# A change to a kernel

A Trainium2 kernel in Tile. Each change is traced through the code before it is run; then its result is given, and at the end why.

## The inputs

The reference program's inputs, by name, type and shape:

~~~text
x: float32 [2, 1024, 256]
ctx_1024: float32 [2, 77, 256]
mask_Bx1xSxS2_bk1: bool [2, 1, 1024, 77]
mask_Bx1xSxS2_ik1: int32 [2, 1, 1024, 77]
mask_BxSxS2_ik1: int32 [2, 1024, 77]
mask_BxS2_bf1: bool [2, 77]
L0_xattn_Wq: float32 [256, 256]
L0_xattn_bq: float32 [256]
L0_xattn_Wk: float32 [256, 256]
L0_xattn_bk: float32 [256]
L0_xattn_Wv: float32 [256, 256]
L0_xattn_bv: float32 [256]
L0_xattn_Wo: float32 [256, 256]
L0_xattn_bo: float32 [256]
L0_ffn_gate_w: float32 [8, 256]
L0_ffn_gate_b: float32 [8]
L0_ffn_expert_w: float32 [8, 256, 256]
L0_ffn_expert_b: float32 [8, 256]
L1_xattn_wq: float32 [256, 256]
L1_xattn_wk: float32 [256, 256]
L1_xattn_wv: float32 [256, 256]
L1_xattn_wo: float32 [256, 256]
L1_xattn_bo: float32 [256]
L1_ffn_rhs: float32 [256, 256]
L2_xattn_gamma: float32 [256]
L2_xattn_beta: float32 [256]
L2_ffn_gate_weight: float32 [8, 256]
L2_ffn_e_score_correction_bias: float32 [8]
L2_ffn_gate_proj: float32 [8, 128, 256]
L2_ffn_up_proj: float32 [8, 128, 256]
L2_ffn_down_proj: float32 [8, 256, 128]
L3_xattn_Wq: float32 [256, 1024]
L3_xattn_Wk: float32 [256, 256]
L3_xattn_Wv: float32 [256, 256]
L3_xattn_Wo: float32 [1024, 256]
L3_xattn_rel_pos_bias: float32 [16, 768]
L3_ffn_router_w: float32 [256, 8]
L3_ffn_router_b: float32 [8]
L3_ffn_w1: float32 [8, 256, 1024]
L3_ffn_b1: float32 [8, 1024]
L3_ffn_w2: float32 [8, 1024, 256]
L3_ffn_b2: float32 [8, 256]
L3_ffn_ow1: float32 [256, 1024]
L3_ffn_ob1: float32 [1024]
L3_ffn_ow2: float32 [1024, 256]
L3_ffn_ob2: float32 [256]
~~~

## The kernel

This version passes the check below. Parts that the changes do not touch are left out, as marked.

~~~python
from contextlib import ExitStack
import concourse.bass as bass
import concourse.tile as tile
from concourse import bass_isa, mybir
from concourse._compat import with_exitstack
F32 = mybir.dt.float32
BF16 = mybir.dt.bfloat16
U8 = mybir.dt.uint8
I32 = mybir.dt.int32
U32 = mybir.dt.uint32
AF = mybir.ActivationFunctionType
ALU = mybir.AluOpType
AX = mybir.AxisListType
PSUM = bass.MemoryType.PSUM
DRAM = bass.MemoryType.DRAM
P = 128
D = 256
KC = D // P
NB, S = 2, 1024
NT = NB * S
G, J = 4, 4
GT = P * J
L = 77
H = 16
HD = 16
E = 8
CAP = 320
HID = 1024
INTER = 128
RELW = S + L - 1
MAXREL = 768
EPS = 1e-5
MASKED = -1e30
MAGIC = 12582912.0
C_ID, C_TRI, C_BLK16, C_BLK64, C_EYE8, C_LT8, C_LT4, C_E320, C_TRASH, C_HEAD, C_END = (
    0, 128, 256, 264, 266, 330, 394, 410, 418, 434, 474
)
NCH = -(-8 * L // P)
@with_exitstack
def tile_layers(ctx: ExitStack, tc: tile.TileContext, a: dict, out: bass.AP):
    nc = tc.nc
    cp = ctx.enter_context(tc.tile_pool(name="const", bufs=1))
    xp = ctx.enter_context(tc.tile_pool(name="xs", bufs=1))
    wp = ctx.enter_context(tc.tile_pool(name="w", bufs=6))
    work = ctx.enter_context(tc.tile_pool(name="work", bufs=2))
    st = ctx.enter_context(tc.tile_pool(name="st", bufs=3))
    ps1 = ctx.enter_context(tc.tile_pool(name="ps1", bufs=1, space=PSUM))
    pst = ctx.enter_context(tc.tile_pool(name="pst", bufs=2, space=PSUM))
    psr = ctx.enter_context(tc.tile_pool(name="psr", bufs=1, space=PSUM))
    dp = ctx.enter_context(tc.tile_pool(name="dram", bufs=1, space=DRAM))
    ps2 = ctx.enter_context(tc.tile_pool(name="ps2", bufs=2, space=PSUM))
    def pbig(name):
        return ps2.tile([P, 2, 512], F32, tag="p2", name=name)
    turn = [0]
    def pone(name):
        turn[0] += 1
        pool, tag = ((ps1, "p1"), (pst, "pt"))[turn[0] % 2]
        return pool.tile([P, 512], F32, tag=tag, name=name)
    def pmid(name):
        return ps1.tile([P, 512], F32, tag="p1", name=name)
    def pside(name):
        return psr.tile([P, 512], F32, tag="pr", name=name)
    def pturn(name):
        return pst.tile([P, 512], F32, tag="pt", name=name)
    cst = cp.tile([P, C_END], F32, name="cst")
    nc.sync.dma_start(cst, a["consts"])
    ident = cst[:, C_ID : C_ID + P]
    xs = []
    for g in range(G):
        xg = xp.tile([P, J, D], F32, name=f"x{g}")
# ... lines 71 to 75 left out
    ctxT = cp.tile([P, KC, NB, L], F32, name="ctxT")
    nc.sync.dma_start(ctxT, a["ctxT"].rearrange("(c p) b k -> p c b k", p=P))
    ctxn = cp.tile([L, NB, D], F32, name="ctxn")
    nc.sync.dma_start(ctxn, a["ctxn"].rearrange("b k d -> k b d"))
    neghalf = cp.tile([P, J], F32, name="neghalf")
    nc.gpsimd.memset(neghalf, -0.5)
    identb = cp.tile([P, P], BF16, name="identb")
    nc.vector.tensor_copy(identb, ident)
    ones = cp.tile([P, P], F32, name="ones")
    nc.gpsimd.memset(ones, 1.0)
    def rowvec(name, n=D, parts=P):
        t = cp.tile([parts, n], F32, name=f"r_{name}")
        nc.sync.dma_start(t, a[name].partition_broadcast(parts))
        return t
    def weight(shape, name):
        return wp.tile(shape, F32, tag="w", name=name)
    def load_square(dst, name):
        nc.sync.dma_start(dst, a[name].rearrange("(c p) n -> p c n", p=P))
    def layernorm(x, out_tile, name, apply=nc.vector):
        stats = st.tile([P, J, 6], F32, tag="bns", name=f"bns_{name}")
        mv = st.tile([P, J, 2], F32, tag="mv", name=f"mv_{name}")
        rstd = st.tile([P, J], F32, tag="rstd", name=f"rstd_{name}")
        for j in range(J):
            nc.vector.bn_stats(stats[:, j, :], x[:, j, :])
            nc.vector.bn_aggr(mv[:, j, :], stats[:, j, :])
        nc.gpsimd.tensor_scalar(rstd, mv[:, :, 1], EPS, None, ALU.add)
        nc.gpsimd.tensor_tensor(rstd, rstd, neghalf, ALU.pow)
        for j in range(J):
            apply.tensor_scalar(
                out_tile[:, j, :], x[:, j, :], mv[:, j, 0:1], rstd[:, j : j + 1],
                ALU.subtract, ALU.mult,
            )
    def normed(g, name, transposed=True, apply=nc.vector):
        xn = work.tile([P, J, D], F32, tag="xn", name=f"xn_{name}")
        layernorm(xs[g], xn, name, apply)
        if not transposed:
            return xn, None
        xnT = work.tile([P, KC, GT], F32, tag="xnT", name=f"xnT_{name}")
        pt = pbig(f"pxnT_{name}")
        for c in range(KC):
            for j in range(J):
                nc.tensor.transpose(
                    pt[:, c, j * P : (j + 1) * P], xn[:, j, c * P : (c + 1) * P], ident
                )
            if c == 0:
                nc.scalar.copy(xnT[:, c, :], pt[:, c, :])
            else:
                nc.vector.tensor_copy(xnT[:, c, :], pt[:, c, :])
        return xn, xnT
    def small_logits(xnT, w, name):
        pl = pone(f"pl_{name}")[:, : J * E].rearrange("p (j e) -> p j e", e=E)
        for j in range(J):
            for kc in range(KC):
                nc.tensor.matmul(
                    pl[:, j, :], xnT[:, kc, j * P : (j + 1) * P], w[:, kc, :],
                    start=(kc == 0), stop=(kc == KC - 1),
                )
        return pl
    def top_mask(v, n, k, name):
        lt = cst[:, C_LT8 : C_LT8 + 64] if n == 8 else cst[:, C_LT4 : C_LT4 + 16]
        lt = lt.rearrange("p (e i) -> p e i", i=n).unsqueeze(1).to_broadcast([P, J, n, n])
        other = v.unsqueeze(2).to_broadcast([P, J, n, n])
        this = v.unsqueeze(3).to_broadcast([P, J, n, n])
        gt = st.tile([P, J, n, n], F32, tag="tm_gt", name=f"gt_{name}")
        eq = st.tile([P, J, n, n], F32, tag="tm_eq", name=f"eq_{name}")
        rank = st.tile([P, J, n], F32, tag="tm_rank", name=f"rank_{name}")
        for j in range(J):
            nc.vector.tensor_tensor(gt[:, j], other[:, j], this[:, j], ALU.is_gt)
            nc.vector.tensor_tensor(eq[:, j], other[:, j], this[:, j], ALU.is_equal)
            nc.vector.tensor_tensor(eq[:, j], eq[:, j], lt[:, j], ALU.mult)
        nc.vector.tensor_tensor(gt, gt, eq, ALU.add)
        nc.vector.tensor_reduce(rank, gt, AX.X, ALU.add)
        m = st.tile([P, J, n], F32, tag="tm_m", name=f"m_{name}")
        nc.vector.tensor_scalar(m, rank, float(k), None, ALU.is_lt)
        return m
    def bc(v, n):
        return v.unsqueeze(len(v.shape)).to_broadcast([*v.shape, n])
    def load_mask(pool, name):
        t = pool.tile([P, G, J * L], a[name].dtype, name=name)
        nc.sync.dma_start(t, a[name].rearrange("(g p j) k -> p g (j k)", p=P, j=J))
        return t
    def mask_bias(mb, mask, op, value=MASKED):
        for g in range(G):
            nc.vector.tensor_scalar(mb[:, g], mask[:, g], 0.0, value, op, ALU.mult)
        return mb.rearrange("p g (j k) -> p g j k", k=L)
    def pipelined(n, *stages):
        for step in range(n + len(stages) - 1):
            for k, stage in enumerate(stages):
                if 0 <= step - k < n:
                    stage(step - k)
    def softmax16(s, scale, name):
        mx = st.tile([P, H], F32, tag="mx", name=f"mx_{name}")
        nc.vector.tensor_reduce(mx, s, AX.X, ALU.max)
        nc.gpsimd.tensor_tensor(s, s, bc(mx, L), ALU.subtract)
        nc.scalar.activation(s, s, AF.Exp, scale=scale)
        sm = st.tile([P, H], F32, tag="sm", name=f"sm_{name}")
        nc.vector.tensor_reduce(sm, s, AX.X, ALU.add)
        nc.vector.reciprocal(sm, sm)
        nc.gpsimd.tensor_tensor(s, s, bc(sm, L), ALU.mult)
    def transposed4(s, pool, name, n):
        pt = pone(f"pPT_{name}")[:L, :]
        for i in range(4):
            nc.tensor.transpose(pt[:, i * P : (i + 1) * P], s[:, i, :], ident)
        t = pool.tile([L, 4, P], F32, tag="PT", name=f"PT_{name}")
        tf = t.rearrange("k i q -> k (i q)")
        if n % 2 == 0:
            nc.scalar.copy(tf, pt)
        else:
            nc.vector.tensor_copy(tf, pt)
        return t
    def wide(m):
        return min(P, 8 * L - m * P)
    def attention(lay, wnames, bo, mb, bq=None, bk=None, bv=None):
# ... lines 189 to 193 left out
        if bq is not None:
            bcol = cp.tile([P, 2, KC], F32, name=f"bcol_{lay}")
# ... lines 196 to 199 left out
        with tc.tile_pool(name=f"at_{lay}", bufs=2) as ap:
            kblk, vblk = [], []
            for b in range(NB):
# ... lines 203 to 209 left out
                kT = ap.tile([P, KC, L], F32, tag="kT", name=f"kT_{lay}{b}")
# ... lines 211 to 217 left out
                kb = ap.tile([P, KC, E, L], F32, tag="kblk", name=f"kblk_{lay}{b}")
# ... lines 219 to 229 left out
                v = ap.tile([L, D], F32, tag="v", name=f"v_{lay}{b}")
# ... lines 231 to 234 left out
                vd = dp.tile([H * L, HD], F32, name=f"vd_{lay}{b}")
# ... lines 236 to 238 left out
                vr = ap.tile([P, 2, NCH, HD], F32, tag="vr", name=f"vr_{lay}{b}")
# ... lines 240 to 248 left out
                vb = ap.tile([P, 2, NCH, 8, HD], F32, tag="vblk", name=f"vblk_{lay}{b}")
# ... lines 250 to 258 left out
            def tokens(g):
                xns[g] = normed(g, f"{lay}{g}", False, nc.vector)[0]
                nc.gpsimd.tensor_tensor(
                    xs[g], xs[g], bo_r.unsqueeze(1).to_broadcast([P, J, D]), ALU.add
                )
            def turned(g):
                xn = xns.pop(g)
                xnTs[g] = xnT = work.tile([P, KC, GT], F32, tag="xnT", name=f"xnT_{lay}{g}")
# ... lines 267 to 276 left out
            def queries(g):
                xnT = xnTs.pop(g)
                qT = ap.tile([P, KC, GT], F32, tag="qT", name=f"qT_{lay}{g}")
# ... lines 280 to 293 left out
            def scores(it):
                g, j = divmod(it, J)
                n = f"{lay}{g}{j}"
                s = ap.tile([P, 2, 8, L], F32, tag="s", name=f"s_{n}", bufs=5)
                for c in range(KC):
# ... lines 299 to 313 left out
                    for i in range(2):
                        sv = sc[:, i].rearrange("p (h k) -> p h k", k=L)
                        mx = st.tile([P, 4], F32, tag="mxc", name=f"mx_{n}{c}{i}", bufs=6)
# ... lines 317 to 322 left out
                    sm = st.tile([P, 8], F32, tag="smc", name=f"sm_{n}{c}", bufs=4)
# ... lines 324 to 327 left out
            def values(it):
# ... lines 329 to 334 left out
                for c in range(KC):
                    t = ap.tile([P, NCH, 2 * P], F32, tag="PT", name=f"PT_{n}{c}")
# ... lines 337 to 358 left out
                cT = ap.tile([P, KC, 2 * P], F32, tag="cT", name=f"cT_{n}")
# ... lines 360 to 371 left out
            def ahead(it):
                g, j = divmod(it, J)
                if g + 1 < G and j < 3:
                    (tokens, turned, queries)[j](g + 1)
            pipelined(G * J, ahead, scores, lambda it: None, lambda it: None, values)
    def layer0_attention():
        attention(
            "a0", ["L0_xattn_Wq", "L0_xattn_Wk", "L0_xattn_Wv", "L0_xattn_Wo"], "L0_xattn_bo",
            mask_bias(mb0, mask0, ALU.not_equal, -MASKED), "L0_xattn_bq", "L0_xattn_bk", "L0_xattn_bv",
        )
    def layer0_ffn():
# ... lines 383 to 392 left out
        gw = cp.tile([P, KC, E], F32, name="gw0")
        nc.sync.dma_start(gw, a["gate0T"].rearrange("(c p) e -> p c e", p=P))
        gb = rowvec("L0_ffn_gate_b", E)
        eb = cp.tile([E, D], F32, name="eb0")
        nc.sync.dma_start(eb, a["L0_ffn_expert_b"])
        for g in range(G):
# ... lines 399 to 401 left out
            lg = st.tile([P, J, E], F32, tag="lg", name=f"lg_{n}")
# ... lines 403 to 406 left out
            mx = st.tile([P, J], F32, tag="gmx", name=f"gmx_{n}")
# ... lines 408 to 413 left out
            gate = st.tile([P, J, E], F32, tag="gate", name=f"gate_{n}")
# ... lines 415 to 418 left out
            gT = st.tile([E, J, P], F32, tag="gT", name=f"gT_{n}", bufs=2)
# ... lines 420 to 439 left out
    def layer1_attention():
        attention(
            "a1", ["L1_xattn_wq", "L1_xattn_wk", "L1_xattn_wv", "L1_xattn_wo"], "L1_xattn_bo",
            mask_bias(mb1, mask1, ALU.is_equal, -MASKED),
        )
    def quantize(dst, src, rs, tmp, vector_scale):
        if vector_scale:
            nc.vector.tensor_tensor(tmp, src, rs, ALU.mult)
            nc.vector.tensor_scalar(tmp, tmp, 127.0, -127.0, ALU.min, ALU.max)
            nc.vector.tensor_scalar(tmp, tmp, MAGIC, None, ALU.add)
        else:
            nc.vector.tensor_scalar(tmp, src, rs, 127.0, ALU.mult, ALU.min)
            nc.vector.tensor_scalar(tmp, tmp, -127.0, MAGIC, ALU.max, ALU.add)
        nc.vector.tensor_scalar(dst, tmp, MAGIC, None, ALU.subtract)
    def layer1_ffn():
        with tc.tile_pool(name="q8", bufs=2) as qp:
            rw = weight([P, KC, D], "rhs")
            load_square(rw, "L1_ffn_rhs")
            am = qp.tile([P, KC, D], F32, name="rhs_am", bufs=1)
# ... lines 459 to 462 left out
            rsc = qp.tile([P, D], F32, name="rhs_scale", bufs=1)
            nc.vector.tensor_tensor(rsc, am[:, 0, :], am[:, 1, :], ALU.max)
            nc.vector.tensor_scalar(rsc, rsc, 1e-12, 1.0 / 127.0, ALU.max, ALU.mult)
            rrs = qp.tile([P, D], F32, name="rhs_rs", bufs=1)
            nc.vector.reciprocal(rrs, rsc)
            rq = qp.tile([P, KC, D], BF16, name="rhs_q", bufs=1)
# ... lines 469 to 471 left out
            for g in range(G):
                n = f"f1{g}"
                xn, _ = normed(g, n, transposed=False)
                lsc = st.tile([P, J], F32, tag="lsc", name=f"lsc_{n}")
                lrs = st.tile([P, J], F32, tag="lrs", name=f"lrs_{n}")
# ... lines 477 to 479 left out
                lq = qp.tile([P, J, D], BF16, tag="lq", name=f"lq_{n}")
                for j in range(J):
                    quantize(lq[:, j, :], xn[:, j, :], lrs[:, j : j + 1], xn[:, j, :], False)
                lqT = qp.tile([P, KC, J, P], BF16, tag="lqT", name=f"lqT_{n}")
                for c in range(KC):
                    pt = pst.tile([P, J, P], BF16, tag="pt", name=f"plq_{n}{c}")
# ... lines 486 to 488 left out
                for j in range(J):
# ... lines 490 to 496 left out
                    y = qp.tile([P, D], F32, tag="y8", name=f"y8_{n}{j}")
# ... lines 498 to 501 left out
    def layer2_attention():
        mb = mask_bias(mask2.bitcast(F32), mask2, ALU.is_equal)
        gamma, beta = rowvec("L2_xattn_gamma"), rowvec("L2_xattn_beta")
        with tc.tile_pool(name="a2", bufs=2) as ap:
            ss, sums = {}, {}
            def scores(g):
                n, b = f"a2{g}", g // 2
                _, xnT = normed(g, n)
                nc.gpsimd.tensor_tensor(
                    xs[g], xs[g], beta.unsqueeze(1).to_broadcast([P, J, D]), ALU.add
                )
                sc = pone(f"psc_{n}").rearrange("p (j k) -> p j k", j=J)[:, :, :L]
                for j in range(J):
                    for kc in range(KC):
                        nc.tensor.matmul(
                            sc[:, j, :], xnT[:, kc, j * P : (j + 1) * P], ctxT[:, kc, b, :],
                            start=(kc == 0), stop=(kc == KC - 1),
                        )
                s = ap.tile([P, J, L], F32, tag="s2", name=f"s_{n}")
                nc.vector.tensor_tensor(s, sc, mb[:, g], ALU.add)
                mx = st.tile([P, J], F32, tag="mx2", name=f"mx_{n}")
                nc.vector.tensor_reduce(mx, s, AX.X, ALU.max)
                nc.vector.tensor_tensor(s, s, bc(mx, L), ALU.subtract)
                nc.scalar.activation(s, s, AF.Exp, scale=1.0 / D**0.5)
                sm = st.tile([P, J], F32, tag="sm2", name=f"sm_{n}")
                nc.vector.tensor_reduce(sm, s, AX.X, ALU.add)
                nc.vector.reciprocal(sm, sm)
                ss[g], sums[g] = s, sm
            def values(g):
                n, b, sm = f"a2{g}", g // 2, sums.pop(g)
                pt = transposed4(ss.pop(g), ap, n, 0)
                o = ap.tile([P, J, D], F32, tag="o2", name=f"o_{n}")
                for j in range(J):
                    po = pone(f"po_{n}{j}")[:, :D]
                    nc.tensor.matmul(po, pt[:, j, :], ctxn[:, b, :], start=True, stop=True)
                    nc.scalar.activation(o[:, j, :], po, AF.Copy, scale=sm[:, j : j + 1])
                layernorm(o, o, f"{n}o")
                nc.gpsimd.tensor_tensor(
                    o, o, gamma.unsqueeze(1).to_broadcast([P, J, D]), ALU.mult
                )
                nc.gpsimd.tensor_tensor(xs[g], xs[g], o, ALU.add)
            pipelined(G, scores, values)
    def layer2_ffn():
# ... lines 545 to 551 left out
        gw = cp.tile([P, KC, E], F32, name="gw2")
        nc.sync.dma_start(gw, a["router2T"].rearrange("(c p) e -> p c e", p=P))
        gb = rowvec("L2_ffn_e_score_correction_bias", E)
        with tc.tile_pool(name="f2", bufs=2) as fp:
            for g in range(G):
# ... lines 557 to 559 left out
                sc = st.tile([P, J, E], F32, tag="sc", name=f"sc_{n}")
# ... lines 561 to 563 left out
                ch = st.tile([P, J, E], F32, tag="ch", name=f"ch_{n}")
# ... lines 565 to 568 left out
                gs = st.tile([P, J, 4], F32, tag="gs", name=f"gs_{n}")
# ... lines 570 to 573 left out
                cw = st.tile([P, J, E], F32, tag="cw", name=f"cw_{n}")
                nc.vector.tensor_tensor(cw, sc, keep, ALU.mult)
                tot = st.tile([P, J], F32, tag="tot", name=f"tot_{n}")
# ... lines 577 to 580 left out
                hT = fp.tile([P, E, GT], F32, tag="hT", name=f"hT_{n}")
                for e in range(E):
# ... lines 583 to 589 left out
                    sg = fp.tile([P, GT], F32, tag="sg", name=f"sg_{n}{e}")
# ... lines 591 to 609 left out
    KV = 4
    HD3 = 64
    def rope(dst_halves, ps, cos, sin, pool, parts, heads, name):
        t1 = pool.tile([parts, heads, HD3], F32, tag=f"r1_{heads}", name=f"r1_{name}")
        t2 = pool.tile([parts, heads, HD3], F32, tag=f"r2_{heads}", name=f"r2_{name}")
# ... lines 615 to 626 left out
    def layer3_attention():
# ... lines 628 to 634 left out
        with tc.tile_pool(name="a3", bufs=2) as ap, tc.tile_pool(name="a3c", bufs=1) as c3:
            cs = c3.tile([P, 2, 2, J, HD3], F32, name="cs")
# ... lines 637 to 642 left out
            csk = c3.tile([L, 2, HD3], F32, name="csk")
            nc.sync.dma_start(csk, a["ropek"].rearrange("i k d -> k i d"))
            m3 = c3.tile([P, NB, L], U8, name="m3")
            nc.sync.dma_start(m3, a["mask3"].partition_broadcast(P))
            mb3 = c3.tile([P, NB, L], F32, name="mb3")
            nc.vector.tensor_scalar(mb3, m3, 0.0, MASKED, ALU.is_equal, ALU.mult)
            kblk, vs = [], []
            for b in range(NB):
# ... lines 651 to 656 left out
                kd = c3.tile([L, KV, 2, HD3], F32, tag="kd", name=f"kd{b}")
# ... lines 658 to 667 left out
                kT = c3.tile([P, KV, L], F32, tag="kT3", name=f"kT3{b}")
                nc.scalar.copy(kT, pkT)
                kb = c3.tile([P, KV, 2, L], F32, name=f"kblk3{b}")
# ... lines 671 to 683 left out
                v = c3.tile([L, D], F32, name=f"v3{b}")
# ... lines 685 to 688 left out
            def queries(it):
# ... lines 690 to 693 left out
                rb = ap.tile([P, H, L], F32, tag="rb", name=f"rb_{n}")
# ... lines 695 to 709 left out
                q = ap.tile([P, H, HD3], F32, tag="q3", name=f"q_{n}")
# ... lines 711 to 715 left out
                qT = ap.tile([P, 8, P], F32, tag="qT3", name=f"qT_{n}")
# ... lines 717 to 725 left out
            def scores(it):
                g, j = divmod(it, J)
                n, qT, rb = f"a3{g}{j}", qTs.pop(it), rbs.pop(it)
                s = ap.tile([P, H, L], F32, tag="s3", name=f"s_{n}")
# ... lines 730 to 748 left out
            def values(it):
# ... lines 750 to 761 left out
                cT = ap.tile([P, 8, P], F32, tag="cT3", name=f"cT_{n}")
# ... lines 763 to 770 left out
            pipelined(G * J, queries, scores, values)
    NSLOT = E * CAP
    buf = dp.tile([NSLOT + NT, D], F32, name="buf")
    ybuf = dp.tile([NSLOT, D], F32, name="ybuf")
    def clear_slots():
        zero = cp.tile([P, D], F32, name="zero")
        nc.gpsimd.memset(zero, 0.0)
        nc.sync.dma_start(
            buf[:NSLOT, :].rearrange("(p r) d -> p r d", p=P),
            zero.unsqueeze(1).to_broadcast([P, NSLOT // P, D]),
        )
    def layer3_ffn():
        rw = cp.tile([P, KC, E], F32, name="rw3")
        nc.sync.dma_start(rw, a["L3_ffn_router_w"].rearrange("(c p) e -> p c e", p=P))
        rb = rowvec("L3_ffn_router_b", E)
        ow1 = weight([P, KC, HID], "ow1")
        load_square(ow1, "L3_ffn_ow1")
        ow2 = weight([P, HID // P, D], "ow2")
        load_square(ow2, "L3_ffn_ow2")
        NH = HID // P
        b1c = cp.tile([P, E + 1, NH], F32, name="b1c")
# ... lines 792 to 794 left out
        ob2 = rowvec("L3_ffn_ob2")
        tri = cst[:, C_TRI : C_TRI + P]
        e320 = cst[:, C_E320 : C_E320 + E]
        carry = cp.tile([P, E], F32, name="carry")
        nc.vector.memset(carry, 0.0)
        valid = cp.tile([P, G, J], F32, name="valid")
        islot = cp.tile([P, 2, G, J], U32, name="islot")
        def relu_bias(dst, src, b1, i):
            if i % 2 == 0:
                nc.scalar.activation(dst, src, AF.Relu, bias=b1)
            else:
                nc.vector.tensor_scalar(dst, src, b1, 0.0, ALU.add, ALU.max)
        with tc.tile_pool(name="f3", bufs=2) as fp:
            for g in range(G):
                n = f"f3{g}"
                xn, xnT = normed(g, n)
                pl = small_logits(xnT, rw, n)
                lg = st.tile([P, J, E], F32, tag="lg", name=f"lg_{n}")
                nc.vector.tensor_tensor(lg, pl, rb.unsqueeze(1).to_broadcast([P, J, E]), ALU.add)
                hot = top_mask(lg, E, 1, n)
                tot = st.tile([P, E], F32, tag="tot3", name=f"tot_{n}")
                nc.vector.tensor_reduce(
                    tot, hot.rearrange("p j e -> p e j"), AX.X, ALU.add
                )
                pr = pone(f"pr_{n}")[:, :E]
                nc.tensor.matmul(pr, tri, tot, start=True, stop=False)
                nc.tensor.matmul(pr, ones, carry, start=False, stop=True)
                nc.vector.tensor_tensor(carry, carry, tot, ALU.add)
                rank = st.tile([P, J, E], F32, tag="rank3", name=f"rank3_{n}")
                nc.vector.tensor_copy(rank[:, 0, :], pr)
                for j in range(1, J):
                    nc.vector.tensor_tensor(
                        rank[:, j, :], rank[:, j - 1, :], hot[:, j - 1, :], ALU.add
                    )
                nc.vector.tensor_tensor(rank, rank, hot, ALU.mult)
                r = st.tile([P, J], F32, tag="r3", name=f"r_{n}")
                nc.vector.tensor_reduce(r, rank, AX.X, ALU.add)
                nc.vector.tensor_tensor(
                    rank, hot, e320.unsqueeze(1).to_broadcast([P, J, E]), ALU.mult
                )
                first = st.tile([P, J], F32, tag="first3", name=f"first_{n}")
                nc.vector.tensor_reduce(first, rank, AX.X, ALU.add)
                v = valid[:, g, :]
                nc.vector.tensor_scalar(v, r, float(CAP), None, ALU.is_lt)
                nc.vector.tensor_tensor(r, r, v, ALU.mult)
                nc.vector.tensor_tensor(r, r, first, ALU.add)
                nc.vector.tensor_copy(islot[:, 0, g, :], r)
                trash = cst[:, C_TRASH + g * J : C_TRASH + (g + 1) * J]
                nc.vector.tensor_tensor(r, r, trash, ALU.subtract)
                nc.vector.tensor_tensor(r, r, v, ALU.mult)
                nc.vector.tensor_tensor(r, r, trash, ALU.add)
                nc.vector.tensor_copy(islot[:, 1, g, :], r)
                for j in range(J):
                    nc.gpsimd.indirect_dma_start(
                        out=buf,
                        out_offset=bass.IndirectOffsetOnAxis(
                            ap=islot[:, 1, g, j : j + 1], axis=0
                        ),
                        in_=xn[:, j, :], in_offset=None,
                    )
                inv = st.tile([P, J], F32, tag="inv3", name=f"inv_{n}")
                nc.vector.tensor_scalar(inv, v, -1.0, 1.0, ALU.mult, ALU.add)
                hT = fp.tile([P, NH, GT], F32, tag="hT3", name=f"hT_{n}")
                for h in range(NH):
                    ph = pone(f"ph_{n}{h}")
                    for kc in range(KC):
                        nc.tensor.matmul(
                            ph, ow1[:, kc, h * P : (h + 1) * P], xnT[:, kc, :],
                            start=(kc == 0), stop=(kc == KC - 1),
                        )
                    relu_bias(hT[:, h, :], ph, b1c[:, E, h : h + 1], h)
                for j in range(J):
                    x = xs[g][:, j, :]
                    po = pone(f"po_{n}{j}")[:, :D]
                    for h in range(NH):
                        nc.tensor.matmul(
                            po, hT[:, h, j * P : (j + 1) * P], ow2[:, h, :],
                            start=(h == 0), stop=(h == NH - 1),
                        )
                    y = fp.tile([P, D], F32, tag="yo3", name=f"yo_{n}{j}")
                    nc.vector.tensor_tensor(y, po, ob2, ALU.add)
                    nc.vector.scalar_tensor_tensor(
                        x, y, inv[:, j : j + 1], x, ALU.mult, ALU.add
                    )
            R = CAP // 80
            for e in range(E):
                w1 = weight([P, KC, HID], f"w1_{e}")
                nc.sync.dma_start(w1, a["L3_ffn_w1"][e].rearrange("(c p) n -> p c n", p=P))
                w2 = weight([P, NH, D], f"w2_{e}")
                nc.sync.dma_start(w2, a["L3_ffn_w2"][e].rearrange("(c p) n -> p c n", p=P))
                b2 = fp.tile([P, D], F32, tag="b2", name=f"b2_{e}")
                nc.sync.dma_start(b2, a["L3_ffn_b2"][e].partition_broadcast(P))
                xe = fp.tile([80, R, D], F32, tag="xe", name=f"xe_{e}")
                nc.sync.dma_start(
                    xe, buf[e * CAP : (e + 1) * CAP, :].rearrange("(r p) d -> p r d", p=80)
                )
                px = pbig(f"px_{e}")
                xT = fp.tile([P, KC, CAP], F32, tag="xT3", name=f"xT_{e}")
                for c in range(KC):
                    for r_ in range(R):
                        nc.tensor.transpose(
                            px[:, c, r_ * 80 : (r_ + 1) * 80], xe[:, r_, c * P : (c + 1) * P],
                            ident[:80, :80],
                        )
                nc.scalar.copy(xT[:, 0, :], px[:, 0, :CAP])
                nc.vector.tensor_copy(xT[:, 1, :], px[:, 1, :CAP])
                hT = fp.tile([P, NH, GT], F32, tag="hT3", name=f"hTe_{e}")
                for h in range(NH):
                    ph = pone(f"phe_{e}{h}")[:, :CAP]
                    for kc in range(KC):
                        nc.tensor.matmul(
                            ph, w1[:, kc, h * P : (h + 1) * P], xT[:, kc, :],
                            start=(kc == 0), stop=(kc == KC - 1),
                        )
                    relu_bias(hT[:, h, :CAP], ph, b1c[:, e, h : h + 1], h)
                ye = fp.tile([P, 3, D], F32, tag="ye", name=f"ye_{e}")
                for m in range(3):
                    rows = min(P, CAP - m * P)
                    po = pone(f"poe_{e}{m}")[:rows, :D]
                    for h in range(NH):
                        nc.tensor.matmul(
                            po, hT[:, h, m * P : m * P + rows], w2[:, h, :],
                            start=(h == 0), stop=(h == NH - 1),
                        )
                    nc.vector.tensor_tensor(ye[:rows, m, :], po, b2[:rows], ALU.add)
                y0 = e * CAP
                nc.sync.dma_start(
                    ybuf[y0 : y0 + 2 * P, :].rearrange("(m p) d -> p m d", p=P), ye[:, 0:2, :]
                )
                nc.sync.dma_start(ybuf[y0 + 2 * P : y0 + CAP, :], ye[: CAP - 2 * P, 2, :])
            for g in range(G):
                for j in range(J):
                    x = xs[g][:, j, :]
                    yt = fp.tile([P, D], F32, tag="yt", name=f"yt_{g}{j}", bufs=4)
                    nc.gpsimd.indirect_dma_start(
                        out=yt, out_offset=None, in_=ybuf,
                        in_offset=bass.IndirectOffsetOnAxis(
                            ap=islot[:, 0, g, j : j + 1], axis=0
                        ),
                    )
                    nc.vector.scalar_tensor_tensor(
                        x, yt, valid[:, g, j : j + 1], x, ALU.mult, ALU.add
                    )
    with tc.tile_pool(name="masks", bufs=1) as mp:
        mask0, mask1, mask2 = (load_mask(mp, f"mask{i}") for i in range(3))
        mb0 = mp.tile([P, G, J * L], BF16, name="mb0")
        mb1 = mp.tile([P, G, J * L], BF16, name="mb1")
# ... lines 942 to 948 left out
    layer3_attention()
    layer3_ffn()
    for g in range(G):
        nc.sync.dma_start(
            out[g * GT : (g + 1) * GT, :].rearrange("(p j) d -> p (j d)", j=J),
            xs[g].rearrange("p j d -> p (j d)"),
        )
def _constants(np):
    c = np.zeros((P, C_END), np.float32)
    p = np.arange(P)
    c[:, C_ID : C_ID + P] = np.eye(P)
    c[:, C_TRI : C_TRI + P] = p[:, None] < p[None, :]
    c[:, C_BLK16 : C_BLK16 + 8] = -(HD**-0.5) * (p[:, None] // 16 == np.arange(8))
    c[:, C_BLK64 : C_BLK64 + 2] = p[:, None] // 64 == np.arange(2)
    c[:, C_EYE8 : C_EYE8 + 64] = np.eye(8).reshape(-1)
    for at, n in ((C_LT8, 8), (C_LT4, 4)):
        i = np.arange(n)
        c[:, at : at + n * n] = (i[None, :] < i[:, None]).reshape(-1)
    c[:, C_E320 : C_E320 + E] = CAP * np.arange(E)
    token = GT * np.arange(G)[None, :, None] + J * p[:, None, None] + np.arange(J)[None, None, :]
    c[:, C_TRASH : C_TRASH + G * J] = E * CAP + token.reshape(P, G * J)
    head = (P * np.arange(NCH)[None, :] + p[:, None]) // L
    c[:, C_HEAD:C_END] = (head[:, :, None] == np.arange(8)).reshape(P, -1)
    return c
def _rope(np):
    inv = 1.0 / np.float32(10000.0) ** (np.arange(0, 64, 2, dtype=np.float32) / np.float32(64))
    f = np.repeat(np.outer(np.arange(S, dtype=np.float32), inv.astype(np.float32)), 2, axis=-1)
    sign = np.where(np.arange(64) < 32, -1.0, 1.0).astype(np.float32)
    return np.stack([np.cos(f), np.sin(f) * sign]).astype(np.float32)
# ... lines 978 to 1003 left out
def kernel(**inputs):
# ... lines 1005 to 1009 left out
    aps = {
        k[3:]: nc.dram_tensor(k, v.shape, mybir.dt.from_np(v.dtype), kind="ExternalInput").ap()
        for k, v in arrays.items()
    }
    out = nc.dram_tensor("out_x", (NT, D), F32, kind="ExternalOutput").ap()
# ... lines 1015 to 1019 left out
~~~

## The check

Each version is built for the chip and then run in the instruction-level simulator with its race detector on. The run must end, and the outputs must be finite and agree with the reference within bounds. A version can fail by a data race, a semaphore race, a deadlock, NaN or inf, wrong values, a read of memory that it has not written, or a refusal by the build. The simulator fills memory that was never written with NaN and refuses most reads of bytes that still belong to an earlier tile. Tile gives a tile its slot at its first write; tiles of one tag take their slots in the order in which the code first writes them, while other ready work may be reordered; a deadlock over slots is found when the kernel is built.

## Change 1, to the kernel above

~~~diff
--- before.py
+++ after.py
@@ -3,6 +3,7 @@
 import concourse.tile as tile
 from concourse import bass_isa, mybir
 from concourse._compat import with_exitstack
+from concourse.ap import dram_disjoint_views
 F32 = mybir.dt.float32
 BF16 = mybir.dt.bfloat16
 U8 = mybir.dt.uint8
@@ -32,7 +33,7 @@
 EPS = 1e-5
 MASKED = -1e30
 MAGIC = 12582912.0
-C_ID, C_TRI, C_BLK16, C_BLK64, C_EYE8, C_LT8, C_LT4, C_E320, C_TRASH, C_HEAD, C_END = (
+C_ID, C_TRI, C_BLK16, C_BLK64, C_EYE8, C_LT8, C_LT4, C_E320, C_TOKEN, C_HEAD, C_END = (
     0, 128, 256, 264, 266, 330, 394, 410, 418, 434, 474
 )
 NCH = -(-8 * L // P)
@@ -624,7 +625,7 @@
             )
         for dst in dst_halves:
             nc.gpsimd.tensor_tensor(dst, t1, t2, ALU.add)
-    def layer3_attention():
+    def layer3_attention(route):
         wq = weight([P, KC, H * HD3], "wq3")
         load_square(wq, "L3_xattn_Wq")
         wkv = weight([P, 2, KC, KV * HD3], "wkv3")
@@ -768,173 +769,214 @@
                         po, cT[:, c, :], wo[:, c, :], start=(c == 0), stop=(c == 7)
                     )
                 nc.vector.tensor_tensor(xs[g][:, j, :], xs[g][:, j, :], po, ALU.add)
-            pipelined(G * J, queries, scores, values)
+            def then(it):
+                if it % J == J - 1:
+                    route(it // J, ap)
+            pipelined(G * J, queries, scores, values, then)
     NSLOT = E * CAP
-    buf = dp.tile([NSLOT + NT, D], F32, name="buf")
-    ybuf = dp.tile([NSLOT, D], F32, name="ybuf")
+    ROW = 2 * D + 1
+    buf = dp.tile([NSLOT + NT, ROW], F32, name="buf")
+    NONE = 1e6
     def clear_slots():
-        zero = cp.tile([P, D], F32, name="zero")
-        nc.gpsimd.memset(zero, 0.0)
-        nc.sync.dma_start(
-            buf[:NSLOT, :].rearrange("(p r) d -> p r d", p=P),
-            zero.unsqueeze(1).to_broadcast([P, NSLOT // P, D]),
-        )
+        none = cp.tile([P, ROW], F32, name="none")
+        nc.gpsimd.memset(none[:, : 2 * D], 0.0)
+        nc.gpsimd.memset(none[:, 2 * D :], NONE)
+        n = (NSLOT + NT) // P
+        for i in range(2):
+            nc.sync.dma_start(
+                buf[i * n // 2 * P : (i + 1) * n // 2 * P, :].rearrange("(p r) d -> p r d", p=P),
+                none.unsqueeze(1).to_broadcast([P, n // 2, ROW]),
+            )
     def layer3_ffn():
         rw = cp.tile([P, KC, E], F32, name="rw3")
         nc.sync.dma_start(rw, a["L3_ffn_router_w"].rearrange("(c p) e -> p c e", p=P))
         rb = rowvec("L3_ffn_router_b", E)
-        ow1 = weight([P, KC, HID], "ow1")
-        load_square(ow1, "L3_ffn_ow1")
-        ow2 = weight([P, HID // P, D], "ow2")
-        load_square(ow2, "L3_ffn_ow2")
         NH = HID // P
         b1c = cp.tile([P, E + 1, NH], F32, name="b1c")
         with nc.allow_non_contiguous_dma(reason="hidden biases by partition"):
             nc.sync.dma_start(b1c[:, :E], a["L3_ffn_b1"].rearrange("e (h p) -> p e h", p=P))
             nc.sync.dma_start(b1c[:, E], a["L3_ffn_ob1"].rearrange("(h p) -> p h", p=P))
-        ob2 = rowvec("L3_ffn_ob2")
         tri = cst[:, C_TRI : C_TRI + P]
         e320 = cst[:, C_E320 : C_E320 + E]
         carry = cp.tile([P, E], F32, name="carry")
-        nc.vector.memset(carry, 0.0)
-        valid = cp.tile([P, G, J], F32, name="valid")
-        islot = cp.tile([P, 2, G, J], U32, name="islot")
+        over = cp.tile([P, 1], F32, name="over")
+        nc.gpsimd.memset(carry, 0.0)
+        nc.gpsimd.memset(over, 0.0)
+        views = iter(dram_disjoint_views(buf, G * J))
         def relu_bias(dst, src, b1, i):
             if i % 2 == 0:
                 nc.scalar.activation(dst, src, AF.Relu, bias=b1)
             else:
                 nc.vector.tensor_scalar(dst, src, b1, 0.0, ALU.add, ALU.max)
-        with tc.tile_pool(name="f3", bufs=2) as fp:
-            for g in range(G):
-                n = f"f3{g}"
-                xn, xnT = normed(g, n)
-                pl = small_logits(xnT, rw, n)
-                lg = st.tile([P, J, E], F32, tag="lg", name=f"lg_{n}")
-                nc.vector.tensor_tensor(lg, pl, rb.unsqueeze(1).to_broadcast([P, J, E]), ALU.add)
-                hot = top_mask(lg, E, 1, n)
-                tot = st.tile([P, E], F32, tag="tot3", name=f"tot_{n}")
-                nc.vector.tensor_reduce(
-                    tot, hot.rearrange("p j e -> p e j"), AX.X, ALU.add
-                )
-                pr = pone(f"pr_{n}")[:, :E]
-                nc.tensor.matmul(pr, tri, tot, start=True, stop=False)
-                nc.tensor.matmul(pr, ones, carry, start=False, stop=True)
-                nc.vector.tensor_tensor(carry, carry, tot, ALU.add)
-                rank = st.tile([P, J, E], F32, tag="rank3", name=f"rank3_{n}")
-                nc.vector.tensor_copy(rank[:, 0, :], pr)
-                for j in range(1, J):
-                    nc.vector.tensor_tensor(
-                        rank[:, j, :], rank[:, j - 1, :], hot[:, j - 1, :], ALU.add
-                    )
-                nc.vector.tensor_tensor(rank, rank, hot, ALU.mult)
-                r = st.tile([P, J], F32, tag="r3", name=f"r_{n}")
-                nc.vector.tensor_reduce(r, rank, AX.X, ALU.add)
+        def route(g, rp):
+            n = f"f3{g}"
+            row = rp.tile([P, J, ROW], F32, tag="row3", name=f"row_{n}")
+            layernorm(xs[g], row[:, :, :D], n)
+            nc.scalar.copy(row[:, :, D : 2 * D], xs[g])
+            nc.gpsimd.tensor_copy(
+                row[:, :, 2 * D], cst[:, C_TOKEN + g * J : C_TOKEN + (g + 1) * J]
+            )
+            xnT = work.tile([P, KC, GT], F32, tag="xnT", name=f"xnT_{n}")
+            for c in range(KC):
+                pt = pside(f"pxnT_{n}{c}")
+                for j in range(J):
+                    nc.tensor.transpose(
+                        pt[:, j * P : (j + 1) * P], row[:, j, c * P : (c + 1) * P], ident
+                    )
+                if c == 0:
+                    nc.scalar.copy(xnT[:, c, :], pt)
+                else:
+                    nc.vector.tensor_copy(xnT[:, c, :], pt)
+            pl = small_logits(xnT, rw, n)
+            lg = st.tile([P, J, E], F32, tag="lg", name=f"lg_{n}")
+            nc.vector.tensor_tensor(lg, pl, rb.unsqueeze(1).to_broadcast([P, J, E]), ALU.add)
+            hot = top_mask(lg, E, 1, n)
+            tot = st.tile([P, E], F32, tag="tot3", name=f"tot_{n}")
+            nc.vector.tensor_reduce(tot, hot.rearrange("p j e -> p e j"), AX.X, ALU.add)
+            pr = pside(f"pr_{n}")[:, :E]
+            nc.tensor.matmul(pr, tri, tot, start=True, stop=False)
+            nc.tensor.matmul(pr, ones, carry, start=False, stop=True)
+            nc.vector.tensor_tensor(carry, carry, tot, ALU.add)
+            rank = st.tile([P, J, E], F32, tag="rank3", name=f"rank3_{n}")
+            nc.vector.tensor_copy(rank[:, 0, :], pr)
+            for j in range(1, J):
                 nc.vector.tensor_tensor(
-                    rank, hot, e320.unsqueeze(1).to_broadcast([P, J, E]), ALU.mult
-                )
-                first = st.tile([P, J], F32, tag="first3", name=f"first_{n}")
-                nc.vector.tensor_reduce(first, rank, AX.X, ALU.add)
-                v = valid[:, g, :]
-                nc.vector.tensor_scalar(v, r, float(CAP), None, ALU.is_lt)
-                nc.vector.tensor_tensor(r, r, v, ALU.mult)
-                nc.vector.tensor_tensor(r, r, first, ALU.add)
-                nc.vector.tensor_copy(islot[:, 0, g, :], r)
-                trash = cst[:, C_TRASH + g * J : C_TRASH + (g + 1) * J]
-                nc.vector.tensor_tensor(r, r, trash, ALU.subtract)
-                nc.vector.tensor_tensor(r, r, v, ALU.mult)
-                nc.vector.tensor_tensor(r, r, trash, ALU.add)
-                nc.vector.tensor_copy(islot[:, 1, g, :], r)
-                for j in range(J):
-                    nc.gpsimd.indirect_dma_start(
-                        out=buf,
-                        out_offset=bass.IndirectOffsetOnAxis(
-                            ap=islot[:, 1, g, j : j + 1], axis=0
-                        ),
-                        in_=xn[:, j, :], in_offset=None,
-                    )
-                inv = st.tile([P, J], F32, tag="inv3", name=f"inv_{n}")
-                nc.vector.tensor_scalar(inv, v, -1.0, 1.0, ALU.mult, ALU.add)
+                    rank[:, j, :], rank[:, j - 1, :], hot[:, j - 1, :], ALU.add
+                )
+            nc.vector.tensor_tensor(rank, rank, hot, ALU.mult)
+            r = st.tile([P, J], F32, tag="r3", name=f"r_{n}")
+            nc.vector.tensor_reduce(r, rank, AX.X, ALU.add)
+            nc.vector.tensor_tensor(
+                rank, hot, e320.unsqueeze(1).to_broadcast([P, J, E]), ALU.mult
+            )
+            first = st.tile([P, J], F32, tag="first3", name=f"first_{n}")
+            nc.vector.tensor_reduce(first, rank, AX.X, ALU.add)
+            o = st.tile([P, J], F32, tag="o3", name=f"o_{n}")
+            nc.vector.tensor_scalar(o, r, float(CAP), None, ALU.is_ge)
+            ot = st.tile([P, 1], F32, tag="ot3", name=f"ot_{n}")
+            nc.vector.tensor_reduce(ot, o, AX.X, ALU.add)
+            nc.vector.tensor_tensor(r, r, first, ALU.add)
+            po = pside(f"pov_{n}")[:, :1]
+            nc.tensor.matmul(po, tri, ot, start=True, stop=False)
+            nc.tensor.matmul(po, ones, over, start=False, stop=True)
+            nc.vector.tensor_tensor(over, over, ot, ALU.add)
+            os = st.tile([P, J], F32, tag="os3", name=f"os_{n}")
+            nc.vector.tensor_scalar(os[:, 0:1], po, float(NSLOT), None, ALU.add)
+            for j in range(1, J):
+                nc.vector.tensor_tensor(
+                    os[:, j : j + 1], os[:, j - 1 : j], o[:, j - 1 : j], ALU.add
+                )
+            nc.vector.tensor_tensor(os, os, r, ALU.subtract)
+            nc.vector.tensor_tensor(os, os, o, ALU.mult)
+            to = st.tile([P, J], U32, tag="to3", name=f"to_{n}")
+            nc.vector.tensor_tensor(to, os, r, ALU.add)
+            for j in range(J):
+                nc.gpsimd.indirect_dma_start(
+                    out=next(views),
+                    out_offset=bass.IndirectOffsetOnAxis(ap=to[:, j : j + 1], axis=0),
+                    in_=row[:, j, :], in_offset=None,
+                )
+        def experts():
+            outs = iter(dram_disjoint_views(out, E * 3 + 16))
+            def load(n, fp, row0, rows, b2):
+                m = -(-rows // P)
+                xe = fp.tile([P, 4, ROW], F32, tag="xe", name=f"xe_{n}")
+                full = rows // P
+                nc.sync.dma_start(
+                    xe[:, :full], buf[row0 : row0 + full * P, :].rearrange("(m p) d -> p m d", p=P)
+                )
+                if full < m:
+                    nc.sync.dma_start(xe[: rows - full * P, full], buf[row0 + full * P : row0 + rows, :])
+                bt = fp.tile([P, D], F32, tag="b2", name=f"b2_{n}")
+                nc.sync.dma_start(bt, b2.partition_broadcast(P))
+                parts = [(i, min(P, rows - i * P)) for i in range(m)]
+                xT = fp.tile([P, KC, GT], F32, tag="xT3", name=f"xT_{n}")
+                for c in range(KC):
+                    px = pone(f"px_{n}{c}")
+                    for i, w in parts:
+                        nc.tensor.transpose(
+                            px[:, i * P : i * P + w], xe[:w, i, c * P : (c + 1) * P],
+                            ident[:w, :w],
+                        )
+                    if c == 0:
+                        nc.scalar.copy(xT[:, c, :rows], px[:, :rows])
+                    else:
+                        nc.vector.tensor_copy(xT[:, c, :rows], px[:, :rows])
+                to = fp.tile([P, 4], U32, tag="ids", name=f"ids_{n}")
+                for lo, hi, w in ((0, full, P), (full, m, rows - full * P)):
+                    if lo < hi:
+                        nc.vector.tensor_copy(to[:w, lo:hi], xe[:w, lo:hi, 2 * D])
+                        nc.gpsimd.tensor_tensor(
+                            xe[:w, lo:hi, D : 2 * D], xe[:w, lo:hi, D : 2 * D],
+                            bt[:w].unsqueeze(1).to_broadcast([w, hi - lo, D]), ALU.add,
+                        )
+                return xe, xT, to, parts, rows
+            def hidden(n, fp, xT, rows, w1, b1):
                 hT = fp.tile([P, NH, GT], F32, tag="hT3", name=f"hT_{n}")
                 for h in range(NH):
-                    ph = pone(f"ph_{n}{h}")
+                    ph = pbig(f"ph_{n}{h // 2}") if h % 2 == 0 else ph
                     for kc in range(KC):
                         nc.tensor.matmul(
-                            ph, ow1[:, kc, h * P : (h + 1) * P], xnT[:, kc, :],
+                            ph[:, h % 2, :rows], w1[:, kc, h * P : (h + 1) * P], xT[:, kc, :rows],
                             start=(kc == 0), stop=(kc == KC - 1),
                         )
-                    relu_bias(hT[:, h, :], ph, b1c[:, E, h : h + 1], h)
-                for j in range(J):
-                    x = xs[g][:, j, :]
-                    po = pone(f"po_{n}{j}")[:, :D]
+                    relu_bias(hT[:, h, :rows], ph[:, h % 2, :rows], b1c[:, b1, h : h + 1], h)
+                return hT
+            def answer(n, fp, hT, w2, xe, to, parts):
+                ye = fp.tile([P, 4, D], F32, tag="ye", name=f"ye_{n}")
+                for i, w in parts:
+                    po = pone(f"poe_{n}{i}")[:w, :D]
                     for h in range(NH):
                         nc.tensor.matmul(
-                            po, hT[:, h, j * P : (j + 1) * P], ow2[:, h, :],
+                            po, hT[:, h, i * P : i * P + w], w2[:, h, :],
                             start=(h == 0), stop=(h == NH - 1),
                         )
-                    y = fp.tile([P, D], F32, tag="yo3", name=f"yo_{n}{j}")
-                    nc.vector.tensor_tensor(y, po, ob2, ALU.add)
-                    nc.vector.scalar_tensor_tensor(
-                        x, y, inv[:, j : j + 1], x, ALU.mult, ALU.add
-                    )
-            R = CAP // 80
-            for e in range(E):
-                w1 = weight([P, KC, HID], f"w1_{e}")
-                nc.sync.dma_start(w1, a["L3_ffn_w1"][e].rearrange("(c p) n -> p c n", p=P))
-                w2 = weight([P, NH, D], f"w2_{e}")
-                nc.sync.dma_start(w2, a["L3_ffn_w2"][e].rearrange("(c p) n -> p c n", p=P))
-                b2 = fp.tile([P, D], F32, tag="b2", name=f"b2_{e}")
-                nc.sync.dma_start(b2, a["L3_ffn_b2"][e].partition_broadcast(P))
-                xe = fp.tile([80, R, D], F32, tag="xe", name=f"xe_{e}")
-                nc.sync.dma_start(
-                    xe, buf[e * CAP : (e + 1) * CAP, :].rearrange("(r p) d -> p r d", p=80)
-                )
-                px = pbig(f"px_{e}")
-                xT = fp.tile([P, KC, CAP], F32, tag="xT3", name=f"xT_{e}")
-                for c in range(KC):
-                    for r_ in range(R):
-                        nc.tensor.transpose(
-                            px[:, c, r_ * 80 : (r_ + 1) * 80], xe[:, r_, c * P : (c + 1) * P],
-                            ident[:80, :80],
-                        )
-                nc.scalar.copy(xT[:, 0, :], px[:, 0, :CAP])
-                nc.vector.tensor_copy(xT[:, 1, :], px[:, 1, :CAP])
-                hT = fp.tile([P, NH, GT], F32, tag="hT3", name=f"hTe_{e}")
-                for h in range(NH):
-                    ph = pone(f"phe_{e}{h}")[:, :CAP]
-                    for kc in range(KC):
-                        nc.tensor.matmul(
-                            ph, w1[:, kc, h * P : (h + 1) * P], xT[:, kc, :],
-                            start=(kc == 0), stop=(kc == KC - 1),
-                        )
-                    relu_bias(hT[:, h, :CAP], ph, b1c[:, e, h : h + 1], h)
-                ye = fp.tile([P, 3, D], F32, tag="ye", name=f"ye_{e}")
-                for m in range(3):
-                    rows = min(P, CAP - m * P)
-                    po = pone(f"poe_{e}{m}")[:rows, :D]
-                    for h in range(NH):
-                        nc.tensor.matmul(
-                            po, hT[:, h, m * P : m * P + rows], w2[:, h, :],
-                            start=(h == 0), stop=(h == NH - 1),
-                        )
-                    nc.vector.tensor_tensor(ye[:rows, m, :], po, b2[:rows], ALU.add)
-                y0 = e * CAP
-                nc.sync.dma_start(
-                    ybuf[y0 : y0 + 2 * P, :].rearrange("(m p) d -> p m d", p=P), ye[:, 0:2, :]
-                )
-                nc.sync.dma_start(ybuf[y0 + 2 * P : y0 + CAP, :], ye[: CAP - 2 * P, 2, :])
-            for g in range(G):
-                for j in range(J):
-                    x = xs[g][:, j, :]
-                    yt = fp.tile([P, D], F32, tag="yt", name=f"yt_{g}{j}", bufs=4)
+                    nc.vector.tensor_tensor(ye[:w, i, :], po, xe[:w, i, D : 2 * D], ALU.add)
                     nc.gpsimd.indirect_dma_start(
-                        out=yt, out_offset=None, in_=ybuf,
-                        in_offset=bass.IndirectOffsetOnAxis(
-                            ap=islot[:, 0, g, j : j + 1], axis=0
-                        ),
-                    )
-                    nc.vector.scalar_tensor_tensor(
-                        x, yt, valid[:, g, j : j + 1], x, ALU.mult, ALU.add
-                    )
+                        out=next(outs),
+                        out_offset=bass.IndirectOffsetOnAxis(ap=to[:w, i : i + 1], axis=0),
+                        in_=ye[:w, i, :], in_offset=None, bounds_check=NT - 1, oob_is_err=False,
+                    )
+            with tc.tile_pool(name="f3", bufs=2) as fp:
+                ow1 = weight([P, KC, HID], "ow1")
+                load_square(ow1, "L3_ffn_ow1")
+                ow2 = weight([P, NH, D], "ow2")
+                load_square(ow2, "L3_ffn_ow2")
+                made = {}
+                def first(k):
+                    if k == 0:
+                        made[k] = (ow1, ow2), load("o0", fp, NSLOT, GT, a["L3_ffn_ob2"])
+                        return
+                    e = k - 1
+                    w1 = weight([P, KC, HID], f"w1_{e}")
+                    nc.sync.dma_start(w1, a["L3_ffn_w1"][e].rearrange("(c p) n -> p c n", p=P))
+                    w2 = weight([P, NH, D], f"w2_{e}")
+                    nc.sync.dma_start(w2, a["L3_ffn_w2"][e].rearrange("(c p) n -> p c n", p=P))
+                    made[k] = (w1, w2), load(f"e{e}", fp, e * CAP, CAP, a["L3_ffn_b2"][e])
+                def second(k):
+                    w, (xe, xT, to, parts, rows) = made[k]
+                    hT = hidden(f"e{k}", fp, xT, rows, w[0], (k - 1) % (E + 1))
+                    made[k] = w[1], hT, xe, to, parts
+                def third(k):
+                    w2, hT, xe, to, parts = made.pop(k)
+                    answer(f"e{k}", fp, hT, w2, xe, to, parts)
+                pipelined(E + 1, first, second, third)
+                pc = pone("pover")[:, :1]
+                nc.tensor.matmul(pc, ones, over, start=True, stop=True)
+                cnt = cp.tile([1, 1], I32, name="cnt")
+                nc.vector.tensor_copy(cnt, pc[:1])
+                more = nc.values_load(
+                    cnt[0:1, 0:1], min_val=0, max_val=NT,
+                    skip_runtime_bounds_check_because="a count of tokens",
+                )
+                with tc.If(more > GT):
+                    for i in range(1, 4):
+                        xe, xT, to, parts, rows = load(
+                            f"o{i}", fp, NSLOT + i * GT, GT, a["L3_ffn_ob2"]
+                        )
+                        hT = hidden(f"o{i}", fp, xT, rows, ow1, E)
+                        answer(f"o{i}", fp, hT, ow2, xe, to, parts)
+        return route, experts
     with tc.tile_pool(name="masks", bufs=1) as mp:
         mask0, mask1, mask2 = (load_mask(mp, f"mask{i}") for i in range(3))
         mb0 = mp.tile([P, G, J * L], BF16, name="mb0")
@@ -946,13 +988,9 @@
         layer2_attention()
     clear_slots()
     layer2_ffn()
-    layer3_attention()
-    layer3_ffn()
-    for g in range(G):
-        nc.sync.dma_start(
-            out[g * GT : (g + 1) * GT, :].rearrange("(p j) d -> p (j d)", j=J),
-            xs[g].rearrange("p j d -> p (j d)"),
-        )
+    route, experts = layer3_ffn()
+    layer3_attention(route)
+    experts()
 def _constants(np):
     c = np.zeros((P, C_END), np.float32)
     p = np.arange(P)
@@ -966,7 +1004,7 @@
         c[:, at : at + n * n] = (i[None, :] < i[:, None]).reshape(-1)
     c[:, C_E320 : C_E320 + E] = CAP * np.arange(E)
     token = GT * np.arange(G)[None, :, None] + J * p[:, None, None] + np.arange(J)[None, None, :]
-    c[:, C_TRASH : C_TRASH + G * J] = E * CAP + token.reshape(P, G * J)
+    c[:, C_TOKEN : C_TOKEN + G * J] = token.reshape(P, G * J)
     head = (P * np.arange(NCH)[None, :] + p[:, None]) // L
     c[:, C_HEAD:C_END] = (head[:, :, None] == np.arange(8)).reshape(P, -1)
     return c
~~~

### Trace

1. Hunks in order.
 - Import of `dram_disjoint_views`.
 - `C_TRASH` renamed `C_TOKEN`, same columns.
 - `layer3_attention(route)` gains a fourth stage `then`, calling `route(it // J, ap)`.
 - `buf` becomes 4608 rows of `ROW` = 513; `ybuf` goes; `clear_slots` fills all rows, id column 1e6.
 - `layer3_ffn` splits into `route` (tag `row3`, tag `xnT`, PSUM tags `pr` and `p1`/`pt`) and `experts` (f3 tags `xe`, `b2`, `xT3`, `ids`, `hT3`, `ye`; three stages over 9 items; an `If`).
 - Output is scattered by token id; constants lose the `E * CAP` offset.

2. `clear_slots`: n = 4608/128 = 36. Trip 0 covers rows 0 to 2304, trip 1 rows 2304 to 4608, each as 128 × 18 × 513. `none` is written in columns 0 to 511 and in column 512 before the DMAs. All of `buf` is written.

3. `route` arithmetic. Are the slots distinct? `o` is taken from `r` before `first` is added. With o = 0, (os − r)·0 + r = r = e·320 + rank. With o = 1 the result is `os` = 2560 + the overflow count. `os[:, 0:1]` comes from `po`, and j = 1..3 add `o[:, j - 1 : j]`. `row` is filled in all 513 columns: layernorm, the scalar copy, and the token copy. Values stay below 2^24, so fp32 is exact. The slots are unique, which the indirect scatters need within and across DMAs.

4. `route` operands. The GpSimd instruction copies SBUF to SBUF. `pside` tiles are read by ScalarE and VectorE, which may read PSUM. The sequence `pxnT` c0, c1, `pr`, `pov` on the one-slot tag `pr` is written and read in turn, each read depending on nothing later in that tag. `carry` and `over` are set by memset before the first route, since `layer3_ffn()` is called before `layer3_attention(route)`.

5. Stage timing of `then`: item 3 reaches it at step 6, after `values(3)` in the same step, so `xs[0]` is final. The last is item 15 at step 18. The bodies of `queries`, `scores` and `values` are partly left out, so their use of tags there is not judged. Space: `row3` adds 2 × 8224 = 16448 bytes during attention, but the total cannot be formed because allocation lines are hidden.

6. View counts. `views` supplies 16, and 4 × 4 scatters use 16. `outs` supplies 40: shared block 4, experts 8 × 3 = 24, `If` 3 × 4 = 12, total 40. Neither iterator runs dry.

7. Item numbering. k = 0 gives (0 − 1) % 9 = 8 = E, the shared bias; k = 1 gives 0; k = 8 gives 7. For rows = 320: full = 2, m = 3, last part 64 rows; `xe[:64, 2]` is loaded, and `ids` is written for `[:64, 2:3]`. Nothing unwritten is read.

8. Ids: empty rows carry 1e6, above `NT - 1`, and `oob_is_err=False` drops them. Real ids are each in exactly one slot. `row[:, :, D : 2 * D]` carries x, to which `bt` is added, then `po`; that is the residual answer.

9. Slot counts in `experts`, by running `pipelined(E + 1, first, second, third)`.
 - Step 0: first(0).
 - Step 1: first(1), second(0).
 - Step 2: first(2), second(1), third(0), in that code order.
 Which tiles live across all three stages? `xT3` is written in first(k) and last read in second(k): at step 2, items 1 and 2 are live, item 0 done. Two slots suffice. `hT3` spans second to third, items 0 and 1: two suffice.

10. `xe` lives longer. It is written in `load`, called from first(k), and last read in `answer`, called from third(k): `nc.vector.tensor_tensor(ye[:w, i, :], po, xe[:w, i, D : 2 * D], ALU.add)`. The pool is `tc.tile_pool(name="f3", bufs=2)` and the `xe` call gives no `bufs`. At step 2, items 0, 1 and 2 all want a slot. Item 2's load DMA needs the slot of item 0, released only after third(0).

11. Can third(0) simply overtake first(2)? Its matmuls need `hT` of item 0 and `w2`, which are ready, so reordering looks possible. Its PSUM tiles decide: `po = pone(f"poe_{n}{i}")`. In first(2), `px = pone(f"px_{n}{c}")` runs for c = 0 and 1, and `pone` alternates `p1` and `pt`, so one `px` stands in each tag. Both are written earlier in the code than any `poe` of item 0. Tiles of one tag are first written in code order, so `poe` of item 0, in either tag, waits for a `px` of item 2.

12. The cycle closes: `px` of item 2 is first written by a transpose that reads `xe` of item 2; that `xe` waits for the release of `xe` of item 0; that release waits for the adds in third(0); those adds read `poe` tiles, which wait behind `px` of item 2. `second(1)` in between uses `pbig`, tag `p2`, and frees nothing here. No engine order or data value enters.

13. Does the same hold elsewhere? `ids` is written in first(k) and read by the scatter in third(k), again three items over two slots; it is fed from `xe`. The `w` tag has 6 slots, two held by `ow1`/`ow2` until the `If`. That leaves four for experts, so at step 3 `w1_2` (item 3) waits for third(1); but `px` of item 3 reads no weight, so that wait alone closes no loop.

14. Tail: `cnt` is written from `pc[:1]` before `values_load`; the `If` covers overflow blocks 1 to 3, rows 3072 to 4607, inside `buf`.

15. Weighing: routing, scatter and residual arithmetic hold on the printed lines. The loop through `xe` (two slots, three live items) and the `p1`/`pt` order arises at step 2 on every schedule. The unformed space total is only a possibility. The forecast is a slot deadlock reported when the kernel is built.

Verdict before the run: it deadlocks (chance of passing: 5 in 100).

### Result

The version deadlocked.

~~~text
DeadlockException: Deadlock detected!
Tile xe_e1_7599 (needed by I-7600, InstDMACopy from kernel.py::885) is waiting for a slot of tag 'xe' of pool 'f3' (bufs=2); all of that tag's slots are held by xe_e0_7545, xe_o0_7521.
Tile b2_e3_7803 (needed by I-7804, InstDMACopy from kernel.py::891) is waiting for a slot of tag 'b2' of pool 'f3' (bufs=2); all of that tag's slots are held by b2_e1_7602, b2_e2_7709.
Tile w2_2_7704 (needed by I-7705, InstDMACopy from kernel.py::954) is waiting for a slot of tag 'w' of pool 'w' (bufs=6); all of that tag's slots are held by ow1_7517, ow2_7519, w1_1_7595, w1_2_7702, w2_0_7543, w2_1_7597.
If the tiles on a line above must be live at the same time, raise bufs= for their tag or give some of them another tag.
  line 1053, in kernel: with tile.TileContext(nc) as tc:
~~~

## Trying a fix

Steps 10 to 12 found it: `xe_e1` is item 2, and `xe_o0` and `xe_e0` (items 0 and 1) hold both slots of tag `xe`. The `b2_e3` and `w2_2` lines follow from it. `xe` needs three slots; `ids`, with the same span (step 13), gets three too.

~~~diff
--- before.py
+++ after.py
@@ -881,5 +881,5 @@
             def load(n, fp, row0, rows, b2):
                 m = -(-rows // P)
-                xe = fp.tile([P, 4, ROW], F32, tag="xe", name=f"xe_{n}")
+                xe = fp.tile([P, 4, ROW], F32, tag="xe", name=f"xe_{n}", bufs=3)
                 full = rows // P
                 nc.sync.dma_start(
@@ -903,5 +903,5 @@
                     else:
                         nc.vector.tensor_copy(xT[:, c, :rows], px[:, :rows])
-                to = fp.tile([P, 4], U32, tag="ids", name=f"ids_{n}")
+                to = fp.tile([P, 4], U32, tag="ids", name=f"ids_{n}", bufs=3)
                 for lo, hi, w in ((0, full, P), (full, m, rows - full * P)):
                     if lo < hi:
~~~

With three slots, `xe` of item 3 needs only third(0), which stands earlier in the code, so `px` never waits on a later `poe`. `w2_2` still waits for third(1), but no `px` reads a weight. The third `xe` slot adds 8224 bytes per partition; the printed `f3` tiles stay below those of the attention pools, so space is likely enough. Faults in the `If` or the scatters may have been hidden. Chance of passing: 85 in 100.

The patched version passed the check.

The run confirms that third slots for `xe` and `ids` together cure the fault, of which the message names `xe`; the patched version was not run on a chip. It keeps the three stages and their overlap and costs 8224 bytes per partition for `xe` and a few for `ids`, which fit. The try's sentence that `w2_2` still waits for third(1) is too narrow: `w2_2` may take any free slot of `w`, so the slot of `w1_1`, last read in `second(2)`, serves it as well as that of `w2_0`, last read in `third(1)`. The `ids` slot was never tested alone, and step 13 gives no loop that needs it. Moving `px` to the idle tag `pr` through `pside` would likely break the same loop, untested.

## Why change 1 failed

The deciding rules are the stated ones: a tile gets its slot at its first write, and tiles of one tag are first written in code order. The second rule keeps `third(0)` behind the `px` tiles of item 2. The message names no PSUM tag, so that link is read from the code. Before the change each expert finished its use of `xe` within one loop trip, so two slots were enough.

On a chip. The build stops while the instructions are being ordered, so no program exists and nothing reaches a chip.

The trace in hindsight. The trace's forecast was right, by the real cause, which steps 10 to 12 decided. Step 5 is false in "after `values(3)` in the same step": `values(3)` runs at step 5 and `then(3)` at step 6, beside `values(4)`. Its conclusion about `xs[0]` holds. Step 13 is false in "`w1_2` (item 3) waits for third(1)": `w1_0` is last read in `second(1)` and leaves its slot to `w1_2`, and `w2_2` is the tile that waits, for `second(2)` to free `w1_1` or `third(1)` to free `w2_0`. The patched version leaves the six slots of `w` alone and passes, so that wait closes no loop. Step 5 left attention tags and space open as left-out lines; the patched version settles that they fit.

To carry over. When a loop is split into pipelined stages, count for each tag the items live from first write to last read in the code's stage order, and check whether another shared tag, here in PSUM, forces the releasing stage behind the one that waits.
